# A change to a kernel

A Trainium2 kernel in raw Bass. Each change is traced through the code before it is run; then its result is given, and at the end why.

## The inputs

From the reference program:

~~~python
kernel_name = 'mk_xattn_ffn_d1_seqx_r2_9a55a3'
~~~

The reference program's inputs, by name, type and shape:

~~~text
x: float32 [2, 2048, 512]
ctx_1024: float32 [2, 77, 512]
L0_xattn_Wq: float32 [512, 512]
L0_xattn_bq: float32 [512]
L0_xattn_Wk: float32 [512, 512]
L0_xattn_bk: float32 [512]
L0_xattn_Wv: float32 [512, 512]
L0_xattn_bv: float32 [512]
L0_xattn_Wo: float32 [512, 512]
L0_xattn_bo: float32 [512]
L0_ffn_Wg: float32 [512, 2048]
L0_ffn_bg: float32 [2048]
L0_ffn_Wu: float32 [512, 2048]
L0_ffn_bu: float32 [2048]
L0_ffn_Wd: float32 [2048, 512]
L0_ffn_bd: float32 [512]
L0_ffn_Wq: float32 [512, 512]
L0_ffn_keys: float32 [4, 64, 2, 64]
L0_ffn_down_embed: float32 [2048, 512]
L0_ffn_up_embed: float32 [2048, 512]
~~~

## The kernel

This version passes the check below. Parts that the changes do not touch are left out, as marked.

~~~python
from contextlib import ExitStack
import concourse.bass as bass
from concourse import mybir
B, T, D = 2, 2048, 512
S, NH, E = 77, 16, 32
F = 2048
NEXP, H, NK, TOP = 2048, 4, 64, 8
P = 128
EPS = 1e-5
KD = D // P
FB = F // P
EB = NEXP // P
ST = 512
TT = ST // P
NST = B * T // ST
HG = P // E
SW = HG * S
NS = NH * S
NC = -(-NS // P)
PAIRS = [(c, g) for g in range(KD) for c in range((g * SW) // P, ((g + 1) * SW - 1) // P + 1)]
NV = len(PAIRS) * P
STAGES = 3
ROOMS = 3
BEGIN = 22
CLEARS = 8
NB = FB + EB
BLOCKS = NST * NB
MLP, EXPERT = 0, 1
HT, HC = H * TOP, H * TOP * TOP
NORM_STEPS = 2
RET_STEPS = 27
RET_COST = [2.1, 2.1, 1.5, 1.9, 2.1, 1.1, 2.5, 1.9, 1.9]
COST = {"keys": 1.5, "vals": 2.0, "stats": 1.0, "root": 0.8, "centre": 0.8, "wq": 1.4, "flip": 1.9, "q": 1.6, "pause": 1.8,
        "score": 1.0, "soft": 2.8, "turn": 0.9, "pv": 1.0, "wo": 0.8, "out": 1.9, "w2": 0.8, "sim": 0.8}
CREDIT = {MLP: 1.0, EXPERT: 0.8}
RATE, FIRST_RATE = 1.3, 1.7
ORDER = ([(MLP, j) for j in range(FB)] + [(EXPERT, j) for j in range(EB)]) * NST
EXPERTS = [n for n, (kind, _) in enumerate(ORDER) if kind == EXPERT]
def attention_pieces(i):
    out = []
    if i and i % (NST // B) == 0:
        out += [("keys", i), ("vals", i)]
    out += [("stats", i, 0, t) for t in range(TT)]
    out += [("root", i, 0, 0, TT)] + [("centre", i, 0, t) for t in range(TT)] + [("wq", i, 0), ("wq", i, 1)]
    out += [("flip", i, 0, t) for t in range(TT)]
    out.append(("pause", i))
    out += [("q", i, g) for g in range(KD)]
    soft = []
    for t in range(TT):
        for g in range(KD):
            out.append(("score", i, t, g))
            if g == 1 and soft:
                out.append(soft.pop())
        soft.append(("soft", i, t))
    out += [soft.pop(), ("pause", i), ("turn", i, 0)]
    done, wo = 0, [("wo", i, k) for k in range(KD)]
    for m, (c, _) in enumerate(PAIRS):
        shared = m + 1 < len(PAIRS) and PAIRS[m + 1][0] == c
        if c + 1 < NC and c == done and not shared:
            done = c + 1
            out.append(("turn", i, done))
        out.append(("pv", i, m))
        if done == NC - 1 and len(wo) > 1:
            out.append(wo.pop(0))
    out += wo + [("pause", i)]
    if i == 0:
        for t in range(TT):
            out.append(("out", i, t))
            if t:
                out.append(("centre", i, 1, t - 1))
            out.append(("root", i, 1, t, t + 1))
        out += [("flip", i, 1, 0), ("centre", i, 1, TT - 1), ("flip", i, 1, 1), ("w2", i, 0), ("flip", i, 1, 2), ("w2", i, 1),
                ("flip", i, 1, 3), ("w2", i, 2), ("w2", i, 3)]
    else:
        out += [("out", i, t) for t in range(TT)]
        out += [("root", i, 1, 0, TT), ("w2", i, 0), ("centre", i, 1, 0), ("centre", i, 1, 1), ("w2", i, 1),
                ("centre", i, 1, 2), ("flip", i, 1, 0), ("centre", i, 1, 3), ("flip", i, 1, 1), ("w2", i, 2),
                ("flip", i, 1, 2), ("w2", i, 3), ("flip", i, 1, 3), ("pause", i)]
    out += [("sim", i, t) for t in range(TT)]
    return out
def segments(n):
    return ("first", "second", "project") if ORDER[n][0] == MLP else ("first", "project")
def interleave():
    log, attended, ready, waiting = [], set(), set(), []
    state = {"tile": 0, "spent": 0.0}
    def retrieval(i):
        for t in range(TT):
            for j, cost in enumerate(RET_COST):
                log.append(("retrieve", i, t, j))
                if j == len(RET_COST) - 1:
                    waiting.extend(("scatter", i, t, k) for k in range(HT))
                    if t == TT - 1:
                        ready.add(i)
                yield cost
    def background():
        yield from retrieval(0)
        for i in range(1, NST):
            while state["tile"] < i - 1 or state["place"] < (BEGIN if i > 1 else 0):
                yield 0.5
            for piece in attention_pieces(i):
                log.append(piece)
                if piece == ("sim", i, TT - 1):
                    attended.add(i)
                yield COST[piece[0]]
            yield from retrieval(i)
    beside = background()
    steps = []
    first_expert = {}
    for n in EXPERTS:
        first_expert.setdefault(n // NB, n)
    for n in range(BLOCKS):
        i = n // NB
        if n % NB == 0:
            state["tile"], state["place"] = i, 0
            while i and i not in attended:
                next(beside)
        at = []
        for part in segments(n):
            for half in range(2):
                state["place"] += 1
                state["spent"] -= (RATE if 0 in ready else FIRST_RATE) * CREDIT[ORDER[n][0]]
                while state["spent"] < 0.0:
                    state["spent"] += next(beside, 1.0)
                due = 2 if len(waiting) > 8 else 1
                if n + 2 >= first_expert[i]:
                    while i not in ready:
                        next(beside)
                    due = max(due, sum(1 for w in waiting if w[1] <= i))
                for _ in range(min(due, len(waiting))):
                    log.append(waiting.pop(0))
                at.append((part, half, log[:]))
                log.clear()
        steps.append(at)
    assert not waiting and not log
    return steps
STEPS = interleave()
def sums_before(n):
    return sum(2 if kind == MLP else 1 for kind, _ in ORDER[:n])
def weights_due(n):
    return [q for q in range(len(EXPERTS))
            if max(EXPERTS[q] - (2 if q % EB else 1), EXPERTS[q - ROOMS] + 1 if q >= ROOMS else 0) == n]
def program(nc, x, ctxT, wqT, wkT, wvT, woT, rqT_in, keyT_in, columns, abv, abo, bd, mlp, exp, out):
    f32, f32r, bf16, u32 = mybir.dt.float32, mybir.dt.float32r, mybir.dt.bfloat16, mybir.dt.uint32
    ALU, ACT, AX = mybir.AluOpType, mybir.ActivationFunctionType, mybir.AxisListType
    stack = ExitStack()
    with stack:
        def sb(name, shape, dt=f32):
            return stack.enter_context(nc.sbuf_tensor(name, shape, dt))
        def sem(name):
            return stack.enter_context(nc.semaphore(name))
        def f(ap):
            return ap.bitcast(f32)
        bank = [stack.enter_context(nc.psum_tensor(f"bank{i}", [P, 512], f32)) for i in range(8)]
        kv_dram = nc.dram_tensor("kv_scratch", (P, NS + NV), f32).ap()
        w2_dram = nc.dram_tensor("w2_scratch", (P, KD * D), f32).ap()
        table = [nc.dram_tensor(f"routing{i}", ((NEXP + HT) * ST, 1), f32).ap() for i in range(NST)]
# ... lines 157 to 159 left out
        pre_pe, pre_dve, pre_act = sem("pre_pe"), sem("pre_dve"), sem("pre_act")
# ... lines 161 to 170 left out
        first_low, second_low, plane_low, keys_low, vals_low = (
            sem("first_low"), sem("second_low"), sem("plane_low"), sem("keys_low"), sem("vals_low"))
# ... lines 173 to 180 left out
        pieces_in = [sem(f"pieces_in{b_}") for b_ in range(B)]
        mat_in = {n: sem(f"mat_in_{n}") for n in ("k", "v", "r")}
        kv_out, w2_out = sem("kv_out"), sem("w2_out")
        plane_in = [sem(f"plane_in{i}") for i in range(2)]
# ... lines 185 to 205 left out
        ROOM = [2 * KD * ST, 4 * ST]
        with ExitStack() as plain:
            z_plain0 = plain.enter_context(nc.sbuf_tensor("plain0", [P, ROOM[0]], f32))
            narrow_plain = plain.enter_context(nc.sbuf_tensor("plain2", [P, ROOM[1]], f32))
# ... lines 210 to 222 left out
        with ExitStack() as early:
            def tmp(name, shape, dt=f32):
                return early.enter_context(nc.sbuf_tensor(name, shape, dt))
# ... lines 226 to 233 left out
        with ExitStack() as plain:
            z_plain1 = plain.enter_context(nc.sbuf_tensor("plain1", [P, ROOM[0]], f32))
# ... lines 236 to 246 left out
        share = [sb(f"share{i}", [P, TT, HT]) for i in range(2)]
        top = sb("top", [P, 2 * HT])
        index = sb("index", [P, 2 * HT], u32)
        index_f = sb("index_f", [P, 2 * HT])
        pos = sb("pos", [P, HT], u32)
        axes = sb("axes", [P, 2 * HT], u32)
        chosen = sb("chosen", [P, 2 * HT])
        best, row, expert, gap, seen = (sb(n, [P, HT]) for n in ("best", "row", "expert", "gap", "seen"))
        total, inv = sb("total", [P, H]), sb("inv", [P, H])
        same, work = sb("same", [P, HT, HT], bf16), sb("work", [P, HT * HT])
        part = work[:, :].rearrange("p (a b) -> p a b", a=HT)
        picked = work[:, 0:2 * HT * TOP].rearrange("p (a b) -> p a b", b=TOP)
        cand = work[:, 2 * HT * TOP:2 * HT * TOP + HC]
        def probs_of(i, t):
            return last_probs[:, :] if t == TT - 1 else z_plain[i % 2][:, t * NS:(t + 1) * NS]
        def norm_at(i, half, t):
            return ((i * 2 + half) * TT + t) * NORM_STEPS
        def roots_at(i, half, t):
            return 1 + half * (t + 1) if i == 0 else 1 + TT + 2 * (i - 1) + half + 1
        planes = []
        for i in range(NST):
            if i and i % (NST // B) == 0:
                planes += [(i, "keys"), (i, "vals")]
            planes += [(i, "wq"), (i, "wo"), (i, "w2")]
        plane_at = {key: 16 * (n // 2 + 1) for n, key in enumerate(planes)}
        def plane_no(i, name):
            return planes.index((i, name)) % 2
        def plane_of(i, name):
            return plane_buffers[plane_no(i, name)]
        def split_at(i, name, k):
            return (i * 3 + ("wq", "wo", "w2").index(name)) * KD + k + 1
        pe_groups = [("k", 0, g) for g in range(KD)] + [("v", 0)]
        pe_groups += [("k", 1, g) for g in range(KD)] + [("v", 1)] + [("w2", k) for k in range(KD)]
        pe_at = {name: n + 1 for n, name in enumerate(pe_groups)}
        dve_groups = []
        for b_ in range(B):
            dve_groups += [("k", b_, g) for g in range(KD)] + [("v", b_)]
        dve_groups += [("w2", 1), ("w2", 3)]
        dve_at = {name: n + 1 for n, name in enumerate(dve_groups)}
        act_groups = [("w2", 0), ("w2", 2)]
        act_at = {name: n + 1 for n, name in enumerate(act_groups)}
        pieces = []
        for h in range(NH):
            r = h * S
            while r < (h + 1) * S:
                c = r // P
                n = min((h + 1) * S, (c + 1) * P) - r
                pieces.append((h, r, c, n))
                r += n
        N_PIECES = len(pieces) * 16
        N_CONST = 4 * 16
        PREPARED = 13
        def turn_bank(i, c):
            return 7 if i or c % 2 == 0 else 5
        def flip(pe, b, col, src, rows=P, cols=P):
            return pe.transpose(bank[b][0:cols, col:col + rows], src, ident[0:rows, 0:rows])
        def three(pe, o, lH, lL, rH, rL, start, stop):
            pe.matmul(o, lH, rH, start=start, stop=False)
            pe.matmul(o, lH, rL, start=False, stop=False)
            return pe.matmul(o, lL, rH, start=False, stop=stop)
        def sync_program(sp):
            for t in range(TT):
                sp.dma_start(xt[0][:, t, :], x_v[0][:, t, :]).then_inc(x_in[0], 16)
            sp.dma_start(plane_of(0, "wq")[:, :, :], wqT).then_inc(plane_in[plane_no(0, "wq")], 16)
            sp.dma_start(cT[:, :, :, :], ctxT).then_inc(ctx_in_sb, 16)
            sp.dma_start(wraw["k"][:, :, :], wkT).then_inc(mat_in["k"], 16)
            sp.dma_start(bias_col[:, :], columns).then_inc(consts_in, 16)
            for dst, src in ((bv_row, abv), (bo_row, abo), (bd_row, bd)):
                sp.dma_start(dst[:, :], src.unsqueeze(0).to_broadcast([P, D])).then_inc(consts_in, 16)
            sp.dma_start(wraw["v"][:, :, :], wvT).then_inc(mat_in["v"], 16)
            sp.wait_ge(consts_made, 5)
            for r in range(2):
                sp.dma_start(kblk[r * NK:(r + 1) * NK, :, r * NK:(r + 1) * NK],
                             keyT_in[r]).then_inc(keys_in, 16)
            sp.dma_start(wraw["r"][:, :, :], rqT_in).then_inc(mat_in["r"], 16)
            def clear(i, c):
                rows = slice(c * NEXP * ST // CLEARS, (c + 1) * NEXP * ST // CLEARS)
                sp.dma_start(table[i][rows, :].rearrange("(p r n) o -> p r (n o)", p=P, n=ST),
                             zero[:, :].unsqueeze(1).to_broadcast([P, NEXP // CLEARS // P, ST])
                             ).then_inc(zeroed[i % 2], 16)
            def prepare(b_):
                sp.wait_ge(pre_dve, dve_at["v", b_])
                sp.wait_ge(consts_made, 7 if b_ else 4)
                for h, r, c, n in pieces:
                    col = PAIRS.index((c, h // HG)) * P + (h % HG) * E
                    sp.dma_start(vexp[b_][r - c * P:r - c * P + n, col:col + E],
                                 vrow[r - h * S:r - h * S + n, b_, h * E:(h + 1) * E]).then_inc(pieces_in[b_], 16)
            def fill1(n):
                if n < BLOCKS:
                    kind, j = ORDER[n]
                    if n >= STAGES:
                        sp.wait_ge(first_low, n - STAGES + 1)
                    o = 2 * D if kind == MLP else D
                    src = mlp[j][:, 0:2 * D] if kind == MLP else exp[j][:, 0:D]
                    sp.dma_start(stage1[n % STAGES][:, 0:o], src).then_inc(stage1_in[n % STAGES], 16)
            def fill2(n):
                if n < BLOCKS:
                    kind, j = ORDER[n]
                    if n >= STAGES:
                        sp.wait_ge(second_low, n - STAGES + 1)
                    src = mlp[j][:, 2 * D:3 * D] if kind == MLP else exp[j][:, D:2 * D]
                    sp.dma_start(stage2[n % STAGES][:, :], src).then_inc(stage2_in[n % STAGES], 16)
            def fill_weights(q):
                i, eb = q // EB, q % EB
                if eb == 0:
                    sp.wait_ge(scattered[i % 2], (i // 2 + 1) * TT * HT * 16)
                if q >= ROOMS:
                    sp.wait_ge(hidden, EXPERTS[q - ROOMS] + 1)
                sp.dma_start(dense[q % ROOMS][:, :],
                             table[i][eb * P * ST:(eb + 1) * P * ST, :].rearrange("(e t) o -> e (t o)", t=ST)
                             ).then_inc(weights_in[q % ROOMS], 16)
            def load_plane(i, name, src):
                at = planes.index((i, name))
                if at > 1:
                    j, last = planes[at - 2]
                    if last == "keys":
                        sp.wait_ge(keys_low, 2)
                    elif last == "vals":
                        sp.wait_ge(vals_low, 2)
                    else:
                        sp.wait_ge(plane_low, split_at(j, last, KD - 1))
                dst = plane_of(i, name)[:, :, :].rearrange("p k d -> p (k d)")
                sp.dma_start(dst[:, 0:src.shape[1]], src).then_inc(plane_in[plane_no(i, name)], 16)
            def flat(w):
                return w.rearrange("p k d -> p (k d)")
            def load_x(i, t):
                if i > 2:
                    sp.wait_ge(out_out[i % 3], 16 * TT * (i // 3))
                sp.dma_start(xt[i % 3][:, t, :], x_v[i][:, t, :]).then_inc(x_in[i % 3], 16)
            def retrieve(i, t, j):
                if i + 1 < NST and j == 0 and t < 2:
                    if (i + 1) % (NST // B) == 0:
                        if t == 0:
                            sp.wait_ge(kv_out, 32)
                            load_plane(i + 1, "keys", kv_dram[:, 0:NS])
                        else:
                            load_plane(i + 1, "vals", kv_dram[:, NS:NS + NV])
                    elif t == 0:
                        load_plane(i + 1, "wq", flat(wqT))
                    else:
                        load_plane(i + 1, "wo", flat(woT))
            def vals(i):
                load_plane(i, "wq", flat(wqT))
            def q(i, g):
                if g == 0 and i % (NST // B) == 0:
                    load_plane(i, "wo", flat(woT))
            def soft(i, t):
                if t == TT - 1:
                    if i == 0:
                        sp.wait_ge(w2_out, 16)
                    load_plane(i, "w2", w2_dram)
            def store(i, t):
                sp.wait_ge(result_summed, i * TT + t + 1)
                sp.dma_start(out_v[i][:, t, :], xt[i % 3][:, t, :]).then_inc(out_out[i % 3], 16)
            pieces_of = {"vals": vals, "q": q, "soft": soft, "retrieve": retrieve}
            def beside(todo):
                for key in todo:
                    if key[0] in pieces_of:
                        pieces_of[key[0]](*key[1:])
            prepare(0)
            sp.wait_ge(consts_made, 8)
            for c in range(CLEARS):
                clear(0, c)
            prepare(1)
            for c in range(CLEARS):
                clear(1, c)
            beside([key for key in attention_pieces(0) if key[0] == "q"])
            sp.wait_ge(pre_dve, dve_at["k", 1, KD - 1])
            sp.dma_start(kv_dram[:, 0:NS], kbd[1][:, :]).then_inc(kv_out, 16)
            sp.wait_ge(pieces_in[1], N_PIECES)
            sp.dma_start(kv_dram[:, NS:NS + NV], vexp[1][:, :]).then_inc(kv_out, 16)
            sp.wait_ge(pre_act, len(act_groups))
            sp.wait_ge(pre_dve, len(dve_groups))
            sp.dma_start(w2_dram, w2_sb[:, :, :].rearrange("p k d -> p (k d)")).then_inc(w2_out, 16)
            sp.wait_ge(w2_out, 16)
            sp.wait_ge(kv_out, 32)
            sp.wait_ge(keys_low, 1)
            sp.wait_ge(vals_low, 1)
            for n in range(STAGES):
                fill1(n)
            fill2(0)
            beside([key for key in attention_pieces(0) if key[0] == "soft"])
            for n in range(BLOCKS):
                i = n // NB
                for place_, (part_, half, todo) in enumerate(STEPS[n]):
                    if place_ == 0:
                        fill1(n + STAGES)
                        fill2(n + 1)
                        for q_ in weights_due(n):
                            fill_weights(q_)
                        if FB - 1 <= n % NB < FB - 1 + CLEARS and i + 2 < NST:
                            clear(i + 2, n % NB - FB + 1)
                        if 3 <= n % NB < 3 + TT and i:
                            store(i - 1, n % NB - 3)
                        if 1 <= n < 1 + TT:
                            load_x(1, n - 1)
                        if NB - 2 * TT <= n % NB < NB - TT and i + 2 < NST:
                            load_x(i + 2, n % NB - NB + 2 * TT)
                    beside(todo)
            for t in range(TT):
                store(NST - 1, t)
            for s in range(3):
                sp.wait_ge(out_out[s], 16 * TT * len(range(s, NST, 3)))
        def tensor_program(pe):
            def keys_of(b_):
                pe.wait_ge(ctx_in_sb, 16)
                pe.wait_ge(mat_in["k"], 16)
                for g in range(KD):
                    if b_:
                        pe.wait_ge(pre_dve, dve_at["k", b_ - 1, g])
                    for k in range(KD):
                        last = pe.matmul(bank[g][:, 0:S], wraw["k"][:, k, g * P:(g + 1) * P], cT[:, k, b_, :],
                                         start=k == 0, stop=k == KD - 1)
                    last.then_inc(pre_pe, 1)
            def vals_of(b_):
                pe.wait_ge(mat_in["v"], 16)
                if b_:
                    pe.wait_ge(pre_dve, dve_at["v", b_ - 1])
                for k in range(KD):
                    last = pe.matmul(bank[4][0:S, :], cT[:, k, b_, :], wraw["v"][:, k, :], start=k == 0, stop=k == KD - 1)
                last.then_inc(pre_pe, 1)
            def fold():
                pe.wait_ge(keys_in, 32)
                pe.wait_ge(mat_in["r"], 16)
                for k in range(KD):
                    pe.wait_ge(pre_dve, dve_at["k", 1, k])
                    for q_ in range(KD):
                        last = pe.matmul(bank[k][:, q_ * P:(q_ + 1) * P], wraw["r"][:, q_, k * P:(k + 1) * P],
                                         kblk[:, q_, :], start=True, stop=True)
                    last.then_inc(pre_pe, 1)
# ... lines 477 to 488 left out
            def q(i, g):
                zT, b = zTs[i % 2], 6 + g % 2
                if g == 0:
                    pe.wait_ge(z_low, (i * 2 + 1) * TT)
                elif g > 1:
                    pe.wait_ge(q_low, i * KD + g - 1)
                pe.wait_ge(plane_low, split_at(i, "wq", g))
                c = (g % 2) * 2 * KD * P
                for k in range(KD):
                    last = three(pe, bank[b][:, :], narrow[:, c + k * P:c + (k + 1) * P],
                                 narrow[:, c + (KD + k) * P:c + (KD + k + 1) * P],
                                 zT[0][:, k, :], zT[1][:, k, :], k == 0, k == KD - 1)
                last.then_inc(q_summed, 1)
            def score(i, t, g):
                tok, b = slice(t * P, (t + 1) * P), 6 + g % 2
                if t == 0 and g < 2:
                    pe.wait_ge(q_low, (i + 1) * KD)
                    pe.wait_ge(keys_low, i // (NST // B) + 1)
                else:
                    pe.wait_ge(softmax_in, 2 * ((i * TT + t) * KD + g - 1))
                c = slice(g * SW, (g + 1) * SW)
                three(pe, bank[b][:, 0:SW], qH[:, g, tok], qL[:, g, tok], keysH[:, c], keysL[:, c],
                      True, True).then_inc(scored, 1)
# ... lines 512 to 524 left out
            def pv(i, m):
# ... lines 526 to 531 left out
                if m == 0:
                    pe.wait_ge(vals_low, i // (NST // B) + 1)
                n = min(P, NS - c * P)
                v = slice(m * P, (m + 1) * P)
# ... lines 536 to 539 left out
            def out_(i, t):
                tok, b, wo = slice(t * P, (t + 1) * P), 6 + t % 2, z_room[i % 2]
                if t == 0:
                    pe.wait_ge(att_low, (i + 1) * KD)
                    pe.wait_ge(plane_low, split_at(i, "wo", KD - 1))
                elif t > 1:
                    pe.wait_ge(x1_summed, i * TT + t - 1)
                for k in range(KD):
                    last = three(pe, bank[b][:, :], qH[:, k, tok], qL[:, k, tok], wo[:, k * D:(k + 1) * D],
                                 wo[:, (KD + k) * D:(KD + k + 1) * D], k == 0, k == KD - 1)
                last.then_inc(wo_summed, 1)
            def sim(i, t):
                tok, b, zT = slice(t * P, (t + 1) * P), 6 + t % 2, zTs[i % 2]
                if t == 0:
                    pe.wait_ge(z_low, (i + 1) * 2 * TT)
                    pe.wait_ge(plane_low, split_at(i, "w2", KD - 1))
                elif t > 1:
                    pe.wait_ge(sims_copied, i * TT + t - 1)
                for k in range(KD):
                    last = three(pe, bank[b][:, :], zT[0][:, k, tok], zT[1][:, k, tok], wide[:, k * D:(k + 1) * D],
                                 wide[:, (KD + k) * D:(KD + k + 1) * D], k == 0, k == KD - 1)
                last.then_inc(sim_summed, 1)
            pieces_of = {"flip": flip_rows, "q": q, "score": score, "turn": turn, "pv": pv, "out": out_, "sim": sim}
            def beside(todo):
                for key in todo:
                    if key[0] in pieces_of:
                        pieces_of[key[0]](*key[1:])
            def bank_free(s, n, which):
                m = n
                while m >= 0 and sums_before(m) > s - 2:
                    m -= 1
                if m < 0:
                    return
                if ORDER[m][0] == MLP and sums_before(m) + 1 == s - 2:
                    pe.wait_ge(hidden, m + 1)
                else:
                    pe.wait_ge(gated, m + 1)
# ... lines 577 to 607 left out
            for key in attention_pieces(0):
# ... lines 609 to 617 left out
                elif key == ("score", 0, TT - 1, KD - 1):
                    fold()
            pe.wait_ge(pre_act, len(act_groups))
            pe.wait_ge(pre_dve, len(dve_groups))
            for n in range(BLOCKS):
                for part_, half, todo in STEPS[n]:
# ... lines 624 to 633 left out
        def vector_program(v):
            def statistics(i, half, t):
# ... lines 636 to 641 left out
                if at:
                    v.wait_ge(normed, at - NORM_STEPS * (1 if t else 2) + (0 if t else NORM_STEPS))
                v.bn_stats(stats[:, t % 2, :], xt[i % 3][:, t, :]).then_inc(normed, 1)
                v.wait_ge(normed, at + 1)
                v.bn_aggr(mv[:, t, :], stats[:, t % 2, :]).then_inc(normed, 1)
            def centre(i, half, t):
                at = (i * 2 + half) * TT + t
                v.wait_ge(rooted, roots_at(i, half, t))
                if t == 0 or roots_at(i, half, t) > roots_at(i, half, t - 1):
                    ts = slice(t, t + 1 if roots_at(i, half, TT - 1) > roots_at(i, half, 0) else TT)
                    v.reciprocal(rstd[:, ts], std[:, ts]).then_inc(inverted, 1)
                v.wait_ge(inverted, roots_at(i, half, t))
                if at >= TT:
                    v.wait_ge(z_flipped, at - TT + 1)
                v.tensor_scalar(zn[t], xt[i % 3][:, t, :], mv[:, t, 0:1], rstd[:, t:t + 1],
                                ALU.subtract, ALU.mult).then_inc(centred, 1)
            def flip_rows(i, half, t):
                zT, tok = zTs[i % 2], slice(t * P, (t + 1) * P)
                v.wait_ge(z_high, (i * 2 + half) * TT + t + 1)
                v.tensor_tensor(zT[1][:, :, tok], bank[6 + t % 2][:, :].rearrange("p (k t) -> p k t", k=KD),
                                f(zT[0][:, :, tok]), ALU.subtract).then_inc(z_low, 1)
            def low_of_wq(i, g):
                c = (g % 2) * 2 * KD * P
                v.wait_ge(plane_high, split_at(i, "wq", g))
                v.tensor_tensor(narrow[:, c + KD * P:c + 2 * KD * P].rearrange("p (k n) -> p k n", k=KD),
                                plane_of(i, "wq")[:, :, g * P:(g + 1) * P],
                                f(narrow[:, c:c + KD * P]).rearrange("p (k n) -> p k n", k=KD),
                                ALU.subtract).then_inc(plane_low, 1)
            def low_of_wo(i, k):
                v.wait_ge(plane_high, split_at(i, "wo", k))
                v.tensor_tensor(z_room[i % 2][:, (KD + k) * D:(KD + k + 1) * D], plane_of(i, "wo")[:, k, :],
                                f(z_room[i % 2][:, k * D:(k + 1) * D]), ALU.subtract).then_inc(plane_low, 1)
            def low_of_w2(i, k):
                v.wait_ge(plane_high, split_at(i, "w2", k))
                v.tensor_tensor(wide[:, (KD + k) * D:(KD + k + 1) * D], plane_of(i, "w2")[:, k, :],
                                f(wide[:, k * D:(k + 1) * D]), ALU.subtract).then_inc(plane_low, 1)
            def low_of_keys(i, src):
                v.wait_ge(kv_high, 2 * (i // (NST // B)) + 1)
                v.tensor_tensor(keysL[:, :], src, f(keysH[:, :]), ALU.subtract).then_inc(keys_low, 1)
            def low_of_vals(i, src):
                v.wait_ge(kv_high, 2 * (i // (NST // B)) + 2)
                v.tensor_tensor(valsL[:, :], src, f(valsH[:, :]), ALU.subtract).then_inc(vals_low, 1)
            def keys(i):
                low_of_keys(i, plane_of(i, "keys")[:, :, :].rearrange("p k d -> p (k d)")[:, 0:NS])
            def vals(i):
                low_of_vals(i, plane_of(i, "vals")[:, :, :].rearrange("p k d -> p (k d)")[:, 0:NV])
            def q(i, g):
                if 1 <= g < KD - 1:
                    low_of_wq(i, g + 1)
                v.wait_ge(q_high, i * KD + g + 1)
                v.scalar_tensor_tensor(qL[:, g, :], bank[6 + g % 2][:, :], bq_c[g], f(qH[:, g, :]),
                                       ALU.add, ALU.subtract).then_inc(q_low, 1)
            def score(i, t, g):
# ... lines 695 to 702 left out
                v.tensor_tensor(probs_of(i, t)[:, g * SW:(g + 1) * SW].rearrange("p (h s) -> p h s", h=HG), view,
                                mx[:, hs].unsqueeze(2).to_broadcast([P, HG, S]), ALU.subtract).then_inc(softmax_in, 1)
            def soft(i, t):
                at = i * TT + t
                p3 = probs_of(i, t).rearrange("p (h s) -> p h s", h=NH)
                v.wait_ge(exped, at + 1)
                if at:
                    v.wait_ge(softmax_den, 2 * at)
                v.tensor_reduce(den[:, :], p3, AX.X, ALU.add).then_inc(softmax_den, 1)
                v.wait_ge(softmax_den, 2 * at + 1)
                if at:
                    v.wait_ge(probs_scaled, at)
                v.reciprocal(rden[:, :], den[:, :]).then_inc(softmax_den, 1)
                v.wait_ge(softmax_den, 2 * at + 2)
                v.tensor_tensor(p3, p3, rden[:, :].unsqueeze(2).to_broadcast([P, NH, S]),
                                ALU.mult).then_inc(probs_scaled, 1)
            def turn(i, c):
                n = min(P, NS - c * P)
                hi, lo = turned[c % 2]
                v.wait_ge(turned_high, i * NC + c + 1)
                v.tensor_tensor(lo[0:n, :], bank[turn_bank(i, c)][0:n, :], f(hi[0:n, :]), ALU.subtract).then_inc(turned_low, 1)
            def pv(i, m):
                g = PAIRS[m][1]
                if m + 1 == len(PAIRS) or PAIRS[m + 1][1] != g:
                    v.wait_ge(att_high, i * KD + g + 1)
                    v.tensor_tensor(qL[:, g, :], bank[6][:, :], f(qH[:, g, :]), ALU.subtract).then_inc(att_low, 1)
            def out_(i, t):
                v.wait_ge(wo_summed, i * TT + t + 1)
                v.wait_ge(row_added, i * 2 * TT + t + 1)
                v.tensor_tensor(xt[i % 3][:, t, :], bank[6 + t % 2][:, :], xt[i % 3][:, t, :],
                                ALU.add).then_inc(x1_summed, 1)
                statistics(i, 1, t)
            def retrieve(i, t, j):
                base = (i * TT + t) * RET_STEPS
                sim = sims[t].rearrange("p (g n) -> p g n", g=2 * H)
# ... lines 738 to 765 left out
                elif j == 3:
# ... lines 767 to 771 left out
                    v.wait_ge(retrieved, base + 9)
                    v.tensor_scalar(axes[:, 0:HT], pos[:, :], 3, None, ALU.logical_shift_right).then_inc(retrieved, 1)
                    v.tensor_scalar(axes[:, HT:2 * HT], pos[:, :], TOP - 1, None, ALU.bitwise_and).then_inc(retrieved, 1)
                elif j == 4:
                    v.wait_ge(retrieved, base + 11)
# ... lines 777 to 807 left out
                elif j == 7:
                    v.wait_ge(retrieved, base + 21)
                    if i > 1:
                        v.wait_ge(scattered[i % 2], (i // 2) * TT * HT * 16)
                    v.tensor_reduce(share[i % 2][:, t, :], part[:, :, :], AX.X, ALU.add).then_inc(retrieved, 1)
                    v.tensor_tensor(same[:, :, :], same[:, :, :], earlier[:, :, :], ALU.mult).then_inc(retrieved, 1)
# ... lines 814 to 822 left out
            pieces_of = {"keys": keys, "vals": vals, "centre": centre, "wq": low_of_wq, "flip": flip_rows, "q": q,
                         "score": score, "soft": soft, "turn": turn, "pv": pv, "wo": low_of_wo, "out": out_,
                         "w2": low_of_w2, "retrieve": retrieve, "stats": statistics}
            def beside(todo):
                for key in todo:
                    if key[0] in pieces_of:
                        pieces_of[key[0]](*key[1:])
            def empty_keys(b_, g):
                v.wait_ge(consts_in, N_CONST)
                v.wait_ge(consts_made, 6 if b_ else 3)
                v.wait_ge(pre_pe, pe_at["k", b_, g])
                for r in range(HG):
                    rows = slice(r * E, (r + 1) * E)
                    col = g * SW + r * S
                    last = v.tensor_scalar(kbd[b_][rows, col:col + S], bank[g][rows, 0:S],
                                           bk_c[g][rows, :], None, ALU.add)
                last.then_inc(pre_dve, 1)
            def empty_vals(b_):
                v.wait_ge(pre_pe, pe_at["v", b_])
                v.tensor_tensor(vrow[0:S, b_, :], bank[4][0:S, :], bv_row[0:S, :], ALU.add).then_inc(pre_dve, 1)
            def split_first(n):
                if n < BLOCKS:
                    o = 2 * D if ORDER[n][0] == MLP else D
                    hi, lo = first[n % 2]
                    v.wait_ge(first_high, n + 1)
                    v.tensor_tensor(lo[:, 0:o], stage1[n % STAGES][:, 0:o], f(hi[:, 0:o]),
                                    ALU.subtract).then_inc(first_low, 1)
            def split_second(n):
                hi, lo = second[n % 2]
                v.wait_ge(second_high, n + 1)
                v.tensor_tensor(lo[:, :], stage2[n % STAGES][:, :], f(hi[:, :]), ALU.subtract).then_inc(second_low, 1)
            def hide(n):
# ... lines 855 to 861 left out
                else:
                    q_ = EXPERTS.index(n)
                    v.wait_ge(weights_in[q_ % ROOMS], 16 * (q_ // ROOMS + 1))
                    v.tensor_tensor(gate[m][:, :], dense[q_ % ROOMS][:, :], gate[m][:, :], ALU.mult).then_inc(hidden, 1)
            def split_hidden(n):
                hi, lo = hid[n % 2]
                v.wait_ge(hidden_high, n + 1)
                v.tensor_tensor(lo[:, :], gate[n % 2][:, :], f(hi[:, :]), ALU.subtract).then_inc(hidden_low, 1)
            def finish(i):
                v.wait_ge(projected, (i + 1) * NB)
                for t in range(TT):
                    v.wait_ge(row_added, (i * 2 + 1) * TT + t + 1)
                    v.tensor_tensor(xt[i % 3][:, t, :], bank[t][:, :], xt[i % 3][:, t, :],
                                    ALU.add).then_inc(result_summed, 1)
            def prepared():
                v.wait_ge(pre_pe, len(pe_groups))
                v.wait_ge(pre_act, len(act_groups))
                v.wait_ge(kv_out, 32)
                v.wait_ge(w2_out, 16)
                v.wait_ge(consts_made, PREPARED)
            for key in attention_pieces(0):
                beside([key])
                if key == ("flip", 0, 0, TT - 1):
                    for g in range(KD):
                        empty_keys(0, g)
                elif key == ("w2", 0, KD - 1):
                    prepared()
                    split_first(0)
                elif key == ("q", 0, KD - 1):
                    low_of_keys(0, kbd[0][:, :])
                elif key == ("score", 0, 1, 0):
                    empty_vals(0)
                elif key[:3] == ("score", 0, 2):
                    empty_keys(1, key[3])
                elif key == ("score", 0, 3, 0):
                    empty_vals(1)
                elif key == ("soft", 0, TT - 1):
                    low_of_vals(0, vexp[0][:, :])
                elif key == ("pv", 0, 2):
                    for k in (1, 3):
                        v.wait_ge(pre_pe, pe_at["w2", k])
                        v.tensor_copy(w2_sb[:, k, :], bank[k][:, :]).then_inc(pre_dve, 1)
            for n in range(BLOCKS):
                for place_, (part_, half, todo) in enumerate(STEPS[n]):
                    if place_ == 0:
                        if n % NB == 2 and n > NB:
                            finish(n // NB - 1)
                        if n:
                            split_hidden(n - 1)
                    elif place_ == 1:
                        split_first(n + 1)
                    elif place_ == 2 and n:
                        split_second(n - 1)
                    if (part_, half) == ("project", 0):
                        hide(n)
                    beside(todo)
            split_hidden(BLOCKS - 1)
            split_second(BLOCKS - 1)
            finish(NST - 1)
        def scalar_program(a):
            def root(i, half, t0, t1):
                a.wait_ge(normed, norm_at(i, half, t1))
                if t0 == 0:
                    a.wait_ge(inverted, roots_at(i, half, 0) - 1)
                a.activation(std[:, t0:t1], mv[:, t0:t1, 1], ACT.Sqrt, bias=EPS).then_inc(rooted, 1)
            def flip_rows(i, half, t):
                zT, tok = zTs[i % 2], slice(t * P, (t + 1) * P)
                a.wait_ge(z_flipped, (i * 2 + half) * TT + t + 1)
                if half == 1 and t == 0:
                    a.wait_ge(wo_summed, (i + 1) * TT)
                a.activation(zT[0][:, :, tok], bank[6 + t % 2][:, :].rearrange("p (k t) -> p k t", k=KD),
                             ACT.Copy).then_inc(z_high, 1)
            def high_of_wq(i, g):
                c = (g % 2) * 2 * KD * P
                a.wait_ge(plane_in[plane_no(i, "wq")], plane_at[i, "wq"])
                if g > 1:
                    a.wait_ge(q_summed, i * KD + g - 1)
                elif i:
                    a.wait_ge(retrieved, i * TT * RET_STEPS)
                a.activation(narrow[:, c:c + KD * P].rearrange("p (k n) -> p k n", k=KD),
                             plane_of(i, "wq")[:, :, g * P:(g + 1) * P], ACT.Copy).then_inc(plane_high, 1)
            def high_of_wo(i, k):
                a.wait_ge(plane_in[plane_no(i, "wo")], plane_at[i, "wo"])
                a.wait_ge(probs_flipped, (i + 1) * NC)
                a.activation(z_room[i % 2][:, k * D:(k + 1) * D], plane_of(i, "wo")[:, k, :], ACT.Copy).then_inc(plane_high, 1)
            def high_of_w2(i, k):
                a.wait_ge(plane_in[plane_no(i, "w2")], plane_at[i, "w2"])
                a.wait_ge(wo_summed, (i + 1) * TT)
                a.activation(wide[:, k * D:(k + 1) * D], plane_of(i, "w2")[:, k, :], ACT.Copy).then_inc(plane_high, 1)
            def keys(i):
                a.wait_ge(plane_in[plane_no(i, "keys")], plane_at[i, "keys"])
                a.wait_ge(pv_summed, i * KD)
                a.activation(keysH[:, :], plane_of(i, "keys")[:, :, :].rearrange("p k d -> p (k d)")[:, 0:NS],
                             ACT.Copy).then_inc(kv_high, 1)
            def vals(i):
                a.wait_ge(plane_in[plane_no(i, "vals")], plane_at[i, "vals"])
                a.activation(valsH[:, :], plane_of(i, "vals")[:, :, :].rearrange("p k d -> p (k d)")[:, 0:NV],
                             ACT.Copy).then_inc(kv_high, 1)
            def q(i, g):
                if 1 <= g < KD - 1:
                    high_of_wq(i, g + 1)
                a.wait_ge(q_summed, i * KD + g + 1)
                a.activation(qH[:, g, :], bank[6 + g % 2][:, :], ACT.Identity, bias=bq_c[g]).then_inc(q_high, 1)
            def score(i, t, g):
                if g == KD - 1:
                    a.wait_ge(softmax_in, 2 * (i * TT + t + 1) * KD)
                    a.activation(probs_of(i, t), probs_of(i, t), ACT.Exp, scale=E ** -0.5).then_inc(exped, 1)
            def turn(i, c):
                n = min(P, NS - c * P)
                a.wait_ge(probs_flipped, i * NC + c + 1)
                a.activation(turned[c % 2][0][0:n, :], bank[turn_bank(i, c)][0:n, :], ACT.Copy).then_inc(turned_high, 1)
            def pv(i, m):
                g = PAIRS[m][1]
                if m + 1 == len(PAIRS) or PAIRS[m + 1][1] != g:
                    a.wait_ge(pv_summed, i * KD + g + 1)
                    a.activation(qH[:, g, :], bank[6][:, :], ACT.Copy).then_inc(att_high, 1)
            def sim(i, t):
                a.wait_ge(sim_summed, i * TT + t + 1)
                a.activation(sims[t], bank[6 + t % 2][:, :], ACT.Copy).then_inc(sims_copied, 1)
            def retrieve(i, t, j):
                if j == 4:
                    a.wait_ge(retrieved, (i * TT + t) * RET_STEPS + 8)
                    a.activation(row[:, :], row[:, :], ACT.Exp).then_inc(retrieval_exp, 1)
            pieces_of = {"keys": keys, "vals": vals, "root": root, "wq": high_of_wq, "flip": flip_rows, "q": q, "score": score,
                         "turn": turn, "pv": pv, "wo": high_of_wo, "w2": high_of_w2, "sim": sim, "retrieve": retrieve}
            def beside(todo):
                for key in todo:
                    if key[0] in pieces_of:
                        pieces_of[key[0]](*key[1:])
            def split_first(n):
                if n < BLOCKS:
                    o = 2 * D if ORDER[n][0] == MLP else D
                    a.wait_ge(stage1_in[n % STAGES], 16 * (n // STAGES + 1))
                    if n > 1:
                        a.wait_ge(summed, sums_before(n - 1))
                    a.activation(first[n % 2][0][:, 0:o], stage1[n % STAGES][:, 0:o], ACT.Copy).then_inc(first_high, 1)
            def split_second(n):
                a.wait_ge(stage2_in[n % STAGES], 16 * (n // STAGES + 1))
                if n > 1:
                    a.wait_ge(projected, n - 1)
                a.activation(second[n % 2][0][:, :], stage2[n % STAGES][:, :], ACT.Copy).then_inc(second_high, 1)
            def silu(n):
                m, (kind, j) = n % 2, ORDER[n]
                s = sums_before(n)
                a.wait_ge(summed, s + 1)
                if n > 1:
                    a.wait_ge(hidden_low, n - 1)
                if kind == MLP:
                    a.activation(gate[m][:, :], bank[4 + s % 2][:, :], ACT.Silu, bias=bg_c[j]).then_inc(gated, 1)
                else:
                    a.activation(gate[m][:, :], bank[4 + s % 2][:, :], ACT.Silu).then_inc(gated, 1)
            def split_hidden(n):
                a.wait_ge(hidden, n + 1)
                if n > 1:
                    a.wait_ge(projected, n - 1)
                a.activation(hid[n % 2][0][:, :], gate[n % 2][:, :], ACT.Copy).then_inc(hidden_high, 1)
            def prepared():
                a.wait_ge(pre_pe, len(pe_groups))
                a.wait_ge(pre_dve, len(dve_groups))
                a.wait_ge(kv_out, 32)
                a.wait_ge(w2_out, 16)
            for key in attention_pieces(0):
                if key == ("q", 0, 0):
                    a.wait_ge(consts_in, N_CONST)
                beside([key])
                if key == ("q", 0, KD - 1):
                    a.wait_ge(pre_dve, dve_at["k", 0, KD - 1])
                    a.activation(keysH[:, :], kbd[0][:, :], ACT.Copy).then_inc(kv_high, 1)
                elif key == ("score", 0, 3, KD - 1):
                    a.wait_ge(pieces_in[0], N_PIECES)
                    a.activation(valsH[:, :], vexp[0][:, :], ACT.Copy).then_inc(kv_high, 1)
                elif key == ("pv", 0, 2):
                    for k in (0, 2):
                        a.wait_ge(pre_pe, pe_at["w2", k])
                        a.activation(w2_sb[:, k, :], bank[k][:, :], ACT.Copy).then_inc(pre_act, 1)
                elif key == ("w2", 0, KD - 1):
                    prepared()
                    split_first(0)
            for n in range(BLOCKS):
                for place_, (_, _, todo) in enumerate(STEPS[n]):
                    if place_ == 0:
                        if n:
                            split_hidden(n - 1)
                        split_first(n + 1)
                    elif place_ == 1 and n:
                        split_second(n - 1)
                    elif place_ == 2:
                        silu(n)
                    beside(todo)
            split_hidden(BLOCKS - 1)
            split_second(BLOCKS - 1)
        def pool_program(g_):
            g_.memset(ident[:, :], 0.0).then_inc(consts_made, 1)
            g_.wait_ge(consts_made, 1)
            g_.affine_select(out=ident[:, :], in_=ident[:, :], compare_op=ALU.not_equal, fill=1.0, base=0,
                             pattern=[[-1, P]], channel_multiplier=1).then_inc(consts_made, 1)
            g_.memset(kbd[0][:, :], 0.0).then_inc(consts_made, 1)
            g_.memset(vexp[0][:, :], 0.0).then_inc(consts_made, 1)
            g_.memset(kblk[:, :, :], 0.0).then_inc(consts_made, 1)
            g_.memset(kbd[1][:, :], 0.0).then_inc(consts_made, 1)
            g_.memset(vexp[1][:, :], 0.0).then_inc(consts_made, 1)
            g_.memset(zero[:, :], 0.0).then_inc(consts_made, 1)
            g_.iota(slot[:, :], pattern=[[1, TOP]], base=0, channel_multiplier=0,
# ... lines 1065 to 1071 left out
            g_.affine_select(out=earlier[:, :, :], in_=earlier[:, :, :], compare_op=ALU.is_gt, fill=0.0, base=0,
                             pattern=[[1, HT], [-1, HT]], channel_multiplier=0).then_inc(consts_made, 1)
            g_.wait_ge(consts_in, N_CONST)
            def flip_rows(i, half, t):
                g_.wait_ge(centred, (i * 2 + half) * TT + t + 1)
                g_.tensor_tensor(xt[i % 3][:, t, :], xt[i % 3][:, t, :], (bd_row if half else bo_row)[:, :],
                                 ALU.add).then_inc(row_added, 1)
            def scatter(i, t, k):
                if t == 0 and k == 0:
                    g_.wait_ge(zeroed[i % 2], 16 * CLEARS * (i // 2 + 1))
                if k == 0:
                    g_.wait_ge(retrieved, (i * TT + t + 1) * RET_STEPS)
                g_.indirect_dma_start(out=table[i], out_offset=bass.IndirectOffsetOnAxis(
                    ap=place[i % 2][:, t, k:k + 1], axis=0), in_=share[i % 2][:, t, k:k + 1],
                    in_offset=None).then_inc(scattered[i % 2], 16)
            pieces_of = {"flip": flip_rows, "scatter": scatter}
            def beside(todo):
                for key in todo:
                    if key[0] in pieces_of:
                        pieces_of[key[0]](*key[1:])
# ... lines 1092 to 1100 left out
def kernel(**inputs):
# ... lines 1102 to 1104 left out
    def given(name):
        return np.asarray(inputs[name])
    def rows(w):
        return w.reshape(KD, P, -1).transpose(1, 0, 2)
# ... lines 1109 to 1126 left out
    for name, a in laid.items():
        a = np.ascontiguousarray(a)
        arrays[f"in_{name}"] = a
        args.append(nc.dram_tensor(f"in_{name}", a.shape, mybir.dt.from_np(a.dtype), kind="ExternalInput").ap())
    args.append(nc.dram_tensor("out_0", (B, T, D), mybir.dt.float32, kind="ExternalOutput").ap())
# ... lines 1132 to 1135 left out
~~~

## The check

Each version is built for the chip and then run in the instruction-level simulator with its race detector on. The run must end, and the outputs must be finite and agree with the reference within bounds. A version can fail by a data race, a semaphore race, a deadlock, NaN or inf, wrong values, a read of memory that it has not written, or a refusal by the build. The simulator fills memory that was never written with NaN and refuses most reads of bytes that still belong to an earlier tile.

## Change 1, to the kernel above

~~~diff
--- before.py
+++ after.py
@@ -81,10 +81,11 @@
 def segments(n):
     return ("first", "second", "project") if ORDER[n][0] == MLP else ("first", "project")
 def interleave():
-    log, attended, ready, waiting = [], set(), set(), []
+    log, attended, ready = [], set(), set()
+    waiting = [("scatter", 0, 0, k) for k in range(HT)]
     state = {"tile": 0, "spent": 0.0}
-    def retrieval(i):
-        for t in range(TT):
+    def retrieval(i, t0=0):
+        for t in range(t0, TT):
             for j, cost in enumerate(RET_COST):
                 log.append(("retrieve", i, t, j))
                 if j == len(RET_COST) - 1:
@@ -93,7 +94,7 @@
                         ready.add(i)
                 yield cost
     def background():
-        yield from retrieval(0)
+        yield from retrieval(0, 1)
         for i in range(1, NST):
             while state["tile"] < i - 1 or state["place"] < (BEGIN if i > 1 else 0):
                 yield 0.5
@@ -267,11 +268,13 @@
         for i in range(NST):
             if i and i % (NST // B) == 0:
                 planes += [(i, "keys"), (i, "vals")]
-            planes += [(i, "wq"), (i, "wo"), (i, "w2")]
+            planes += [(i, "wq"), (i, "wo")] + ([(i, "w2")] if i else [])
         plane_at = {key: 16 * (n // 2 + 1) for n, key in enumerate(planes)}
         def plane_no(i, name):
             return planes.index((i, name)) % 2
         def plane_of(i, name):
+            if (i, name) == (0, "w2"):
+                return w2_sb
             return plane_buffers[plane_no(i, name)]
         def split_at(i, name, k):
             return (i * 3 + ("wq", "wo", "w2").index(name)) * KD + k + 1
@@ -319,6 +322,7 @@
                 sp.dma_start(kblk[r * NK:(r + 1) * NK, :, r * NK:(r + 1) * NK],
                              keyT_in[r]).then_inc(keys_in, 16)
             sp.dma_start(wraw["r"][:, :, :], rqT_in).then_inc(mat_in["r"], 16)
+            sp.dma_start(plane_of(0, "wo")[:, :, :], woT).then_inc(plane_in[plane_no(0, "wo")], 16)
             def clear(i, c):
                 rows = slice(c * NEXP * ST // CLEARS, (c + 1) * NEXP * ST // CLEARS)
                 sp.dma_start(table[i][rows, :].rearrange("(p r n) o -> p r (n o)", p=P, n=ST),
@@ -388,11 +392,11 @@
             def vals(i):
                 load_plane(i, "wq", flat(wqT))
             def q(i, g):
-                if g == 0 and i % (NST // B) == 0:
+                if g == 0 and i and i % (NST // B) == 0:
                     load_plane(i, "wo", flat(woT))
             def soft(i, t):
-                if t == TT - 1:
-                    if i == 0:
+                if t == TT - 1 and i:
+                    if i == 1:
                         sp.wait_ge(w2_out, 16)
                     load_plane(i, "w2", w2_dram)
             def store(i, t):
@@ -408,16 +412,13 @@
             for c in range(CLEARS):
                 clear(0, c)
             prepare(1)
-            for c in range(CLEARS):
-                clear(1, c)
-            beside([key for key in attention_pieces(0) if key[0] == "q"])
             sp.wait_ge(pre_dve, dve_at["k", 1, KD - 1])
             sp.dma_start(kv_dram[:, 0:NS], kbd[1][:, :]).then_inc(kv_out, 16)
-            sp.wait_ge(pieces_in[1], N_PIECES)
-            sp.dma_start(kv_dram[:, NS:NS + NV], vexp[1][:, :]).then_inc(kv_out, 16)
             sp.wait_ge(pre_act, len(act_groups))
             sp.wait_ge(pre_dve, len(dve_groups))
             sp.dma_start(w2_dram, w2_sb[:, :, :].rearrange("p k d -> p (k d)")).then_inc(w2_out, 16)
+            sp.wait_ge(pieces_in[1], N_PIECES)
+            sp.dma_start(kv_dram[:, NS:NS + NV], vexp[1][:, :]).then_inc(kv_out, 16)
             sp.wait_ge(w2_out, 16)
             sp.wait_ge(kv_out, 32)
             sp.wait_ge(keys_low, 1)
@@ -425,7 +426,9 @@
             for n in range(STAGES):
                 fill1(n)
             fill2(0)
-            beside([key for key in attention_pieces(0) if key[0] == "soft"])
+            retrieve(0, 0, 0)
+            for c in range(CLEARS):
+                clear(1, c)
             for n in range(BLOCKS):
                 i = n // NB
                 for place_, (part_, half, todo) in enumerate(STEPS[n]):
@@ -887,6 +890,10 @@
                 elif key == ("w2", 0, KD - 1):
                     prepared()
                     split_first(0)
+                    split_first(1)
+                elif key == ("sim", 0, 0):
+                    for j in range(len(RET_COST)):
+                        retrieve(0, 0, j)
                 elif key == ("q", 0, KD - 1):
                     low_of_keys(0, kbd[0][:, :])
                 elif key == ("score", 0, 1, 0):
@@ -908,7 +915,7 @@
                             finish(n // NB - 1)
                         if n:
                             split_hidden(n - 1)
-                    elif place_ == 1:
+                    elif place_ == 1 and n:
                         split_first(n + 1)
                     elif place_ == 2 and n:
                         split_second(n - 1)
@@ -945,7 +952,12 @@
                 a.wait_ge(probs_flipped, (i + 1) * NC)
                 a.activation(z_room[i % 2][:, k * D:(k + 1) * D], plane_of(i, "wo")[:, k, :], ACT.Copy).then_inc(plane_high, 1)
             def high_of_w2(i, k):
-                a.wait_ge(plane_in[plane_no(i, "w2")], plane_at[i, "w2"])
+                if i:
+                    a.wait_ge(plane_in[plane_no(i, "w2")], plane_at[i, "w2"])
+                elif k % 2:
+                    a.wait_ge(pre_dve, dve_at["w2", k])
+                else:
+                    a.wait_ge(pre_act, act_at["w2", k])
                 a.wait_ge(wo_summed, (i + 1) * TT)
                 a.activation(wide[:, k * D:(k + 1) * D], plane_of(i, "w2")[:, k, :], ACT.Copy).then_inc(plane_high, 1)
             def keys(i):
@@ -1037,11 +1049,14 @@
                 elif key == ("w2", 0, KD - 1):
                     prepared()
                     split_first(0)
+                    a.wait_ge(plane_low, split_at(0, "w2", KD - 1))
+                    split_first(1)
+                elif key == ("sim", 0, TT - 2):
+                    retrieve(0, 0, 4)
             for n in range(BLOCKS):
                 for place_, (_, _, todo) in enumerate(STEPS[n]):
-                    if place_ == 0:
-                        if n:
-                            split_hidden(n - 1)
+                    if place_ == 0 and n:
+                        split_hidden(n - 1)
                         split_first(n + 1)
                     elif place_ == 1 and n:
                         split_second(n - 1)
~~~

### Trace

1. Hunks in diff order.
- `interleave`: `waiting` starts with 32 scatters of (0,0); `retrieval(0, 1)` skips t=0.
- `planes`: drops (0,"w2"), shifting the parity and `plane_at` of later planes; `plane_of(0,"w2")` is `w2_sb`.
- SP: loads (0,"wo") early, on `plane_in[1]`.
- SP `q` and `soft`: no loads for i=0; the `w2_out` wait moves to i=1.
- SP prologue: `clear(1,c)` moves later; the `vexp[1]` store follows the w2 store; `retrieve(0,0,0)` is called by hand.
- Vector: `split_first(1)` and nine `retrieve(0,0,j)` join the prologue; the loop skips `split_first(1)`.
- Scalar: `high_of_w2` waits on `pre_dve`/`pre_act` at i=0; a `plane_low` wait and `split_first(1)` are added; exp (0,0) follows sim 2; the loop skips n=0.

2. Schedule. NST=8, NB=32, TT=4, HT=32. Retrieval t=0 leaves STEPS on all engines. Vector replaces its nine parts, scalar its only part j=4, and SP its only effective part (t=0, j=0, load of (1,"wq")). The 32 scatters are seeded, and the background generator appends t=1..3. Total: 128 scatters for tile 0, matching `TT * HT * 16` in `fill_weights`. Is `state["place"]` read before it is set? It is assigned at n=0 before any `next(beside)`. The first scatter waits `retrieved >= 27`, reached by vector's prologue.

3. Plane numbering. New list: 0 wq0, 1 wo0, 2 wq1, 3 wo1, 4 w2_1, 5 wq2, 6 wo2, 7 w2_2, ..., 11 keys4, 12 vals4, 13 wq4, 14 wo4.
- (1,wq): buffer 0, target 32; its load waits for planes[0], `plane_low >= 4`.
- (1,wo): buffer 1, target 32; waits for `plane_low >= 8`.
- (1,w2): buffer 0, target 48; waits for split_at(1,wq,3)=16.
- (2,wq): index 5 waits for (1,wo), 20. (2,wo): index 6 waits for (1,w2), 24.
- (4,keys) waits for (3,wo), (4,vals) for (3,w2), (4,wq) for `keys_low >= 2`, (4,wo) for `vals_low >= 2`.

Does `split_at` still count right without the plane (0,w2)? Vector still runs `low_of_w2(0,k)` four times, so tile 0 ends at 12. Each reload of a buffer follows the last low subtraction, which itself waited for the scalar read. No count is short, and the next `plane_in` increment cannot meet the earlier wait.

4. Data of `w2_sb`. Scalar writes k=0,2 with `pre_act` 1,2; vector writes k=1,3 with `pre_dve`. `dve_groups` has ten k/v entries, so ("w2",1)=11 and ("w2",3)=12. `high_of_w2(0,1)` waits 11, (0,3) waits 12; even k waits its own completions through `pre_act`. Vector's `low_of_w2` waits `plane_high`, incremented after scalar's wait. For even k that carries scalar's write across; for odd k it carries vector's own completion back. Source and destination are SBUF, the slices `[:, k, :]` agree with `[P, KD, D]` as used by the stores, and every byte is written first.

5. Reuse of `w2_sb` bytes. `early` closes before later tensors, and the allocations in lines 226-233 and 236-246 are left out. Could `stage1`, `stage2` or `first` share bytes with `w2_sb`? SP's `fill1(0..2)` and `fill2(0)` wait `w2_out`, `kv_out`, `keys_low`, `vals_low`, not `plane_low`. If a stage lay on `w2_sb`, the fills would race with `high_of_w2`. Likewise scalar's `split_first(0)` is not behind `low_of_w2(0,3)`, while `split_first(1)` is, through `a.wait_ge(plane_low, split_at(0, "w2", KD - 1))`. It is only a guess that this wait fits only `first[1]` overlapping the tensor: it stands before every later scalar instruction too, such as `silu(0)` writing `gate[0]`, and the layout is not printed. The question stays open.

6. Early load of wo. The old load came after `prepare(1)`, hence after `pre_dve` reached ("v",1). The new one follows only `consts_made >= 5`. Does `plane_buffers[1]` share bytes with `wraw` or `cT`? Its declaration is left out. `plane_of(0,"wq")` is loaded as SP's second kind of transfer, at the very start, so at least one plane buffer is free then; for buffer 1 no printed line decides.

7. SP order and deadlock. SP now waits `pre_act >= 2` and `pre_dve >= 12` before storing `vexp[1]`. Those need `fold` and the copies at ("pv",0,2). PV needs `vexp[0]` pieces from `prepare(0)`, already issued, and high_of_wo needs `plane_in[1] >= 16`, already issued. Neither needs `vexp[1]` in DRAM or `clear(1)`. Scalar and vector reach `prepared()` only after w2 pieces, and those no longer need SP's w2 load. SP then waits `keys_low` and `vals_low`, which come before pv. No cycle.

8. `split_first(1)`. Scalar waits `stage1_in[1] >= 16` (SP's `fill1(1)`) and `plane_low >= 12`. Vector gives 12 at `low_of_w2(0,3)`, before its `prepared()` and before waiting `first_high >= 1` or 2. Vector then gives `first_low` 1 and 2. In the loops n=0 skips the call on both engines and n=1 does `split_first(2)`, with `summed >= sums_before(1)` = 2. Each block is split once. At the last n the function's `n < BLOCKS` guard holds.

9. Prologue retrieval. Vector runs j=0..8 after key ("sim",0,0). Scalar's `sim(0,0)`, `(0,1)`, `(0,2)` need only PE's sums; PE's `sim(0,2)` waits `sims_copied >= 1`. Scalar then waits `retrieved >= 8`. Vector's parts up to j=3 use `sims[0]` or what parts 0 and 1 found in it; their exact waits are partly left out. Part j=4 and later can wait for `retrieval_exp` 1, which scalar supplies without needing them. Scalar's `sim(0,3)` comes after exp and nothing in retrieval t=0 needs it. The cycle suspicion closes.
Do the retrieval buffers overlap early data? Vector's writes come after `prepared()`: `pre_pe`, `pre_act`, `kv_out >= 32`, `w2_out >= 16`, `consts_made >= 13`. The `w2_sb` readers have finished too: scalar's last read is behind `plane_high`, awaited by `low_of_w2(0,3)`. Vector's own last read is covered too: scalar waits `plane_low >= 12` before its `split_first(1)`, and vector waits for that call's `first_high` before its retrieval.

10. Clears. `clear(1,c)` gives `zeroed[1]` 128, waited by `scatter(1,0,0)`; SP issues them before its block loop, and they read persistent `zero`. `clear(2,c)` starts at n=15, after `fill_weights(0)` in the same place waited for all of `scattered[0]`, hence after pool's `zeroed[0] >= 128` was passed. The count of 16 per DMA is awaited in full, as the Trainium skill's page "DMA: Bandwidth & Descriptors" demands.
The two `kv_out` stores share a semaphore but are awaited only at 32. `soft(1,3)` reads `w2_dram` after `w2_out >= 16`, already met in the prologue.

11. Weighing. Counts, data sources, plane parity and queue order all close. What remains is overlap of `w2_sb` with stages or `first[0]`, and of `plane_buffers[1]` with early inputs; both would show as a data race, and neither is shown by a printed line. The riskiest new access is reading `w2_sb` late; if `first[1]` overwrites it, that closes at the added `plane_low` wait. The forecast is a pass, with a data race as the main alternative.

Verdict before the run: it passes the check (chance of passing: 72 in 100).

### Result

The version passed the check. It also gave the right result on a Trainium2 chip.

## Why change 1 passed

A near version deadlocked:

~~~text
DeadlockException: Deadlock detected!
simulate(): machine quiescent with 54 timeline(s) still parked — deadlock:
  core 0 I-13987: parked on SemWait { wait: SyncWait { sync_type: semaphore, id: 122, ant_name: Some("retrieved"), wait_mode: sem_ge_imm, wait_value: Some(27), wait_reg: None }, receive_overhead_ns: 7 }
  core 0 I-159: parked on SemWait { wait: SyncWait { sync_type: semaphore, id: 126, ant_name: Some("first_low"), wait_mode: sem_ge_imm, wait_value: Some(2), wait_reg: None }, receive_overhead_ns: 0 }
[cut]
~~~

From that version to this one:

~~~diff
--- before.py
+++ after.py
@@ -424,8 +424,8 @@
             sp.wait_ge(keys_low, 1)
             sp.wait_ge(vals_low, 1)
-            sp.wait_ge(plane_low, split_at(0, "w2", KD - 1))
             for n in range(STAGES):
                 fill1(n)
             fill2(0)
+            retrieve(0, 0, 0)
             for c in range(CLEARS):
                 clear(1, c)
@@ -891,4 +891,8 @@
                     prepared()
                     split_first(0)
+                    split_first(1)
+                elif key == ("sim", 0, 0):
+                    for j in range(len(RET_COST)):
+                        retrieve(0, 0, j)
                 elif key == ("q", 0, KD - 1):
                     low_of_keys(0, kbd[0][:, :])
@@ -912,5 +916,5 @@
                         if n:
                             split_hidden(n - 1)
-                    elif place_ == 1:
+                    elif place_ == 1 and n:
                         split_first(n + 1)
                     elif place_ == 2 and n:
@@ -1046,9 +1050,12 @@
                     prepared()
                     split_first(0)
+                    a.wait_ge(plane_low, split_at(0, "w2", KD - 1))
+                    split_first(1)
+                elif key == ("sim", 0, TT - 2):
+                    retrieve(0, 0, 4)
             for n in range(BLOCKS):
                 for place_, (_, _, todo) in enumerate(STEPS[n]):
-                    if place_ == 0:
-                        if n:
-                            split_hidden(n - 1)
+                    if place_ == 0 and n:
+                        split_hidden(n - 1)
                         split_first(n + 1)
                     elif place_ == 1 and n:
~~~

The riskiest edit takes `("retrieve", 0, 0, j)` out of `STEPS` (`retrieval(0, 1)`) while `waiting` still starts with 32 scatters of (0,0). Pool's first scatter waits `g_.wait_ge(retrieved, (i * TT + t + 1) * RET_STEPS)`, which is 27, so those 27 increments must come from elsewhere. Vector's new loop, `for j in range(len(RET_COST))` calling `retrieve(0, 0, j)`, supplies them. Scalar's `retrieve(0, 0, 4)` supplies the Exp, which waits `retrieved` 8. The rule comes from the code: a `wait_ge` passes only if the increments reach its value.

The near version kept the seed and the shortened schedule but had neither call, and a timeline parked on `retrieved` 27. The message names no engine. Pool's scatter must stop there; vector's `retrieve(0, 1, 0)`, base 27, likely stops too, though its wait is left out. That call is in the first place of block 0, before the loop's `split_first(1)` at `place_ == 1`. This fits the other parked wait, `first_low` 2, likely on SP in `fill1(4)` or on the tensor engine. Here `split_first(1)` runs in both prologues and the loops skip it at block 0, so it happens once.

SP's `retrieve(0, 0, 0)` likewise restores the load of (1,"wq"). How its absence alone would fail is not run.

The trace in hindsight. The forecast was right. Steps 2 and 9 decided it: the 27 increments removed from the schedule return through vector's nine calls and scalar's Exp, and scalar reaches that Exp without needing vector to finish. Step 8 rightly counts block 1 as split once.

Steps 5 and 6 rest on left-out allocations. Step 5's remark that the added `plane_low` wait "fits only `first[1]` overlapping the tensor" is a guess about the layout, and step 11 leans on it. Step 9 rests in part on left-out waits of vector's `retrieve`. The simulator pass settles that no unordered overlap was reported for `w2_sb` or the early load of wo; the layout itself stays unknown. The correct result on the chip is a separate fact.

To carry over. When a generated schedule drops work but keeps its consumers, check on every engine that the hand-placed calls supply all its increments and loads exactly once. Check also that they come before the first wait that counts them.
